# A change to a kernel

A Trainium2 kernel in raw Bass. Each change is traced through the code before it is run; then its result is given, and at the end why.

## The inputs

From the reference program:

~~~python
kernel_name = 'mk_macaron_d2_jaxref_r8_7617b0'
~~~

The reference program's inputs, by name, type and shape:

~~~text
L0_attn_x: float32 [4, 1024, 256]
L0_attn_wq: float32 [256, 256]
L0_attn_wk: float32 [256, 256]
L0_attn_wv: float32 [256, 256]
L0_attn_wo: float32 [256, 256]
L0_ffn_wq_gate: int32 [704, 256]
L0_ffn_s_gate: float32 [704]
L0_ffn_wq_up: int32 [704, 256]
L0_ffn_s_up: float32 [704]
L0_ffn_wq_down: int32 [256, 704]
L0_ffn_s_down: float32 [256]
L1_attn_W_qkv: float32 [256, 768]
L1_attn_W_o: float32 [256, 256]
L1_ffn_w_norm: float32 [256]
L1_ffn_w_router: float32 [256, 32]
L1_ffn_w_gate: float32 [32, 256, 176]
L1_ffn_w_up: float32 [32, 256, 176]
L1_ffn_w_down: float32 [32, 176, 256]
L1_ffn_sw_gate: float32 [256, 704]
L1_ffn_sw_up: float32 [256, 704]
L1_ffn_sw_down: float32 [704, 256]
L1_ffn_w_shared_gate: float32 [256, 1]
~~~

## The kernel

This version passes the check below. Parts that the changes do not touch are left out, as marked.

~~~python
import itertools
from contextlib import ExitStack
import concourse.bass as bass
from concourse import mybir
import numpy as np
F32 = mybir.dt.float32
BF16 = mybir.dt.bfloat16
F16 = mybir.dt.float16
I32 = mybir.dt.int32
U32 = mybir.dt.uint32
ALU = mybir.AluOpType
ACT = mybir.ActivationFunctionType
AX = mybir.AxisListType
P = 128
B, T, D = 4, 1024, 256
NTOK = B * T
NT = NTOK // P
TPB = T // P
KC = D // P
NH, HD = 16, 16
FF = 704
FB = -(-FF // P)
NE, TOPK, CAP, EF = 32, 4, 128, 176
EH = EF // 2
DEEP = 4
CT = 4
NCH = NT // CT
CW = CT * P
SUMS = 16
TRASH = P
# ... lines 31 to 37 left out
START = 1
CONST = {}
_at = 0
for _name, _w in (("ident", P), ("tri", P), ("mask_qk", P), ("mask_kq", P), ("expert", NE),
                  ("iota", P), ("token_hi", NT), ("token_lo", NT), ("spare", 1), ("rows", NH * T // 2), ("turns", 2 * T)):
# ... lines 43 to 48 left out
def constants():
# ... lines 50 to 59 left out
    token = p[:, None] + P * np.arange(NT)[None, :]
# ... lines 61 to 66 left out
    for _ in range(3):
        part = (rest.view(np.uint32) & np.uint32(0xFFFF0000)).view(np.float32)
        parts.append(part)
# ... lines 70 to 72 left out
    rows[6:9] = np.repeat(P * (np.arange(TPB) - TPB // 2), P)
    rows[9:12] = np.tile(p, TPB)
# ... lines 75 to 85 left out
class Core:
    def __init__(self, nc, ctx, dram):
        self.nc, self.dram, self.sems = nc, dram, []
        def sb(name, shape, dt=F32):
            return ctx.enter_context(nc.sbuf_tensor(name, shape, dt))
        self.x = sb("x", [P, NT, D])
        self.mv = sb("mv", [P, NT, 2])
        self.rstd = sb("rstd", [P, NT])
# ... lines 94 to 99 stand in the diff
        self.cdT = ctx.enter_context(self.nc.sbuf_tensor("cdT", [P, FB, D], F16))
        self.hscale = ctx.enter_context(self.nc.sbuf_tensor("hscale", [P, FB, 2], F32))
        self.oscale = ctx.enter_context(self.nc.sbuf_tensor("oscale", [P, D], F32))
        self.wqkvT = ctx.enter_context(self.nc.sbuf_tensor("wqkvT", [P, KC, 3 * D], F32))
        self.woT = ctx.enter_context(self.nc.sbuf_tensor("woT", [P, KC, D], F32))
    def second_weights(self, ctx):
        self.wgT = ctx.enter_context(self.nc.sbuf_tensor("wgT", [P, KC, FF], F32))
        self.wuT = ctx.enter_context(self.nc.sbuf_tensor("wuT", [P, KC, FF], F32))
        self.wdT = ctx.enter_context(self.nc.sbuf_tensor("wdT", [P, FB, D], F32))
    def clear_semaphores(self):
# ... lines 110 to 125 stand in the diff
        core.sems.append(semaphore)
        return semaphore
    return sb, ps, sem
def prepare_phase(core):
    nc, dram = core.nc, core.dram
    with ExitStack() as ctx:
        sb, ps, sem = scope(core, ctx)
# ... lines 133 to 141 left out
        bn = sb("p_bn", [P, NT, 6])
# ... lines 143 to 147 left out
        r_in, scaled, bned = sem("p_r_in"), sem("p_scaled"), sem("p_bned")
        tp = [ps(f"p_tp{i}", [P, 4, P]) for i in range(4)]
        c_in, q_in, s_in, w_in, x_in = sem("p_c_in"), sem("p_q_in"), sem("p_s_in", 0), sem("p_w_in"), [sem(f"p_x_in{b}") for b in range(B)]
        deq, turned, kept, stat = sem("p_deq"), sem("p_turned"), sem("p_kept"), sem("p_stat")
        jobs = []
        for q, (src, dst) in enumerate(((fg, core.cgT), (fu, core.cuT))):
            for kc in range(KC):
                for j in range(FB):
                    jobs.append((src[0:hid(j), j, kc * P:(kc + 1) * P], hid(j), P,
                                 dst[:, kc, j * P:j * P + hid(j)]))
        for j in range(FB):
            for kc in range(KC):
                jobs.append((fd[:, kc, j * P:j * P + hid(j)], P, hid(j), core.cdT[0:hid(j), j, kc * P:(kc + 1) * P]))
        nq = len(jobs)
        for w in range(4):
            dst = core.wqkvT if w < 3 else core.woT
            off = w * D if w < 3 else 0
            for kc in range(KC):
                for m in range(KC):
                    jobs.append((wn[:, w, m, kc * P:(kc + 1) * P], P, P,
# ... lines 168 to 170 left out
        with nc.Block() as block:
# ... lines 172 to 192 left out
            def _(act):
                for b in range(B):
                    act.dma_start(core.x[:, b * TPB:(b + 1) * TPB, :],
# ... lines 196 to 203 left out
            def _(dve):
                nc.vector.memset(core.eps[:, 0:1], LN_EPS)
                nc.vector.memset(core.eps[:, 1:2], RMS_EPS)
                dve.wait_ge(c_in, START + 16)
                nc.vector.tensor_copy(core.ident_b[:], core.const("ident"))
                for t in range(NT):
                    if t % TPB == 0:
                        dve.wait_ge(x_in[t // TPB], START + 16)
                    nc.vector.bn_stats(bn[:, t, :], core.x[:, t, :]).then_inc(bned, 1)
# ... lines 213 to 241 left out
                nc.vector.reciprocal(inv[:], top[:]).then_inc(scaled, 1)
# ... lines 243 to 246 left out
                for t in range(NT):
                    dve.wait_ge(bned, START + t + 1)
                    nc.vector.bn_aggr(core.mv[:, t, :], bn[:, t, :])
# ... lines 250 to 264 left out
def ffn0_phase(core, tag):
    nc = core.nc
    with ExitStack() as ctx:
        sb, ps, sem = scope(core, ctx)
# ... lines 269 to 273 left out
        silu2_s = sem(tag + "silu2")
# ... lines 275 to 278 left out
        hh_ready, hl_ready, out_s = sem(tag + "hh_s"), sem(tag + "hl_s"), sem(tag + "out_s")
        bn = sb(tag + "bn", [P, CT, 6])
# ... lines 281 to 284 left out
        meaned = sem(tag + "meaned")
        tp = ps(tag + "tp", [P, 2, KC, 2 * P])
        gate = ps(tag + "gate", [P, 2, CW])
        up = ps(tag + "up", [P, 2, CW])
        down = ps(tag + "down", [P, 2, 512])
        root, scales = sem(tag + "root"), sem(tag + "scales")
        normed, turned, xh_ready, xT_ready = (sem(tag + n) for n in ("normed", "turned", "xh_ready", "xT_ready"))
        gu_ready, silu_ready, h_ready = sem(tag + "gu"), sem(tag + "silu_s"), sem(tag + "h")
        down_ready, x_done, stats = sem(tag + "down_s"), sem(tag + "x_done"), sem(tag + "stats")
        ident = core.const("ident")
        nc.all_engine_barrier()
        with nc.Block() as block:
            def every(eng, chunk):
                chunk(0, 0, 2)
                with eng.Fori(0, (NCH - 4) // 2) as it:
                    for n in range(2):
                        chunk(it * 2 + n + 1, 1 - n, 2)
                for c in range(NCH - 3, NCH):
                    chunk(c, c % 2, NCH - 1 - c)
            @block.tensor
            def _(pe):
# ... lines 306 to 315 left out
                def gate_up(c, s, j):
# ... lines 317 to 321 left out
                    for w, acc in ((core.cgT, gate), (core.cuT, up)):
                        for k in range(KC):
                            for part in (xh, xl):
                                last = nc.tensor.matmul(acc[0:r, j % 2, :], w[:, k, j * P:j * P + r], part[:, s, k, :],
# ... lines 326 to 346 left out
                for i in range(CT):
                    down_proj(NCH - 1, 1, i)
            @block.gpsimd
            def _(pool):
                def add(c, i):
                    t = c * CT + i
                    pool.wait_ge(out_s, START + t + 1)
                    nc.gpsimd.tensor_tensor(at(core.x, t), out[:, i % 2, :], at(core.x, t), ALU.add).then_inc(x_done, 1)
# ... lines 355 to 362 left out
                for i in range(CT):
                    add(NCH - 1, i)
            @block.scalar
            def _(act):
                nc.scalar.activation(core.rstd[:], core.mv[:, :, 1], ACT.Sqrt, bias=core.eps[:, 0:1]).then_inc(root, 1)
# ... lines 368 to 382 left out
                def chunk(c, s, ahead):
                    for j in range(FB):
                        tanh(c, j)
                        if j:
                            upper_part(c, s, j - 1)
                        if j == 3 and ahead:
                            keep_xT(c + 1, 1 - s)
# ... lines 390 to 395 stand in the diff
                nc.vector.reciprocal(core.rstd[:], core.rstd[:]).then_inc(scales, 1)
                dve.wait_ge(scales, START + 1)
                nc.vector.tensor_scalar(core.rstd[:], core.rstd[:], LIFT, None, ALU.mult).then_inc(scales, 1)
                dve.wait_ge(scales, START + 2)
                def means(c):
# ... lines 401 to 407 left out
                def normalise(c, i):
# ... lines 409 to 413 left out
                    nc.vector.tensor_scalar(xn[:, i, :], at(core.x, t), mean[:, i:i + 1],
                                            col(core.rstd, t), ALU.subtract, ALU.mult).then_inc(normed, 1)
# ... lines 416 to 430 left out
                def residual(c, i):
                    t = c * CT + i
                    dve.wait_ge(down_ready, START + t + 1)
                    dve.wait_ge(x_done, START + c * CT + max(i - 1, 0))
                    nc.vector.tensor_tensor(out[:, i % 2, :], down[:, i % 2, 0:D], core.oscale[:], ALU.mult).then_inc(out_s, 1)
                def statistics(c, i):
                    dve.wait_ge(scales, START + 1)
                    dve.wait_ge(x_done, START + c * CT + i + 1)
                    nc.vector.bn_stats(bn[:, i, :], at(core.x, c * CT + i)).then_inc(stats, 1)
                def aggregate(c):
                    dve.wait_ge(stats, START + c * (CT + 1) + CT)
                    nc.vector.memset(carrier[:], 0.0)
                    for i in range(CT):
                        last = nc.vector.bn_aggr(mv4[:, i, :], bn[:, i, :])
                    last.then_inc(stats, 1)
                    dve.wait_ge(stats, START + (c + 1) * (CT + 1))
                    nc.vector.tensor_copy(core.mv[:, bass.ds(c * CT, CT), :], mv4[:])
# ... lines 448 to 472 left out
                every(dve, chunk)
                for i in range(CT):
                    residual(NCH - 1, i)
                for i in range(CT):
                    statistics(NCH - 1, i)
# ... lines 478 to 483 stand in the diff
    VALS = 2
    XW = D + NE
    XG = 2 * DEEP
    ROWS = 4
    STEPS = 17
    LAG = 3
    acc = dram["acc"]
    slots = [(c, j) for c in range(NCH) for j in range(FB)] + [(NCH, j) for j in range(CT + 1)]
    FIRST = NS * FB + 3
# ... lines 493 to 506 stand in the diff
        return max((m for m in range(n) if acc_bank(m) == acc_bank(n)), default=-1)
# ... lines 508 to 514 stand in the diff
        silu2 = sb(tag + "silu2", [P, 2, CW])
        hT = sb(tag + "hT", [P, 2, FB, CW])
        wn = sb(tag + "wn", [P, KC])
        wr = sb(tag + "wr", [P, KC, NR])
        both = sb(tag + "both", [P, NT])
        keep = sb(tag + "keep", [P, NT])
        shift = sb(tag + "shift", [P, NT])
        tmp = sb(tag + "tmp", [P, NT])
        zero = sb(tag + "zero", [P, XW])
# ... lines 524 to 529 left out
        hgate = sb(tag + "hgate", [P, NT])
# ... lines 531 to 537 left out
        before_ = sb(tag + "before", [P, RT + 1, NE], BF16)
        pos = sb(tag + "pos", [P, RT, TOPK])
        vals = sb(tag + "vals", [P, NT, VALS], BF16)
# ... lines 541 to 545 left out
        wgu = sb(tag + "wgu", [P, DEEP, KC, 2 * EF])
        wd = sb(tag + "wd", [EH, DEEP, 2, D])
        xg = sb(tag + "xg", [P, XG, XW])
        xgT = sb(tag + "xgT", [P, 2, KC, P])
        e_silu = sb(tag + "e_silu", [P, 2, EF])
        e_silu2 = sb(tag + "e_silu2", [P, 2, EF])
# ... lines 552 to 558 stand in the diff
        ranks = bank[:, 5, 0:RT * NE].rearrange("p (i e) -> p i e", i=RT)
        table = bank[:, 7, 0:VALS * NE].rearrange("p (v e) -> p v e", v=VALS)
        e_dn, e_ht, e_gu, e_tp = bank[:, 5, 0:D], bank[0:EH, 1, 0:D], bank[:, 6, 0:2 * EF], bank[:, 7, 0:D]
        names = ("w_in s_in zeroed root1 root2 scales setup cleared normed turned xT_kept logit_s lg_kept shifted exp_s gated route "
                 "masked ranked ranks_used pos_s chosen marked spotted tabled index_s gu silu_s silu2_s h_s down_s scaled x_done "
                 "e_turned xgT_s e_gu_s e_silu_s e_silu2_s e_h_s h_turned hT_s dn_s y_s posted finished stats aggregated sent")
        (w_in, s_in, zeroed, root1, root2, scales, setup, cleared, normed, turned, xT_kept, logit_s, lg_kept, shifted, exp_s, gated, route,
         masked, ranked, ranks_used, pos_s, chosen, marked, spotted, tabled, index_s, gu_ready, silu_ready, silu2_s, h_ready, down_ready, scaled,
         x_done, e_turned, xgT_s, e_gu_s, e_silu_s, e_silu2_s, e_h_s, h_turned, hT_s, dn_s, y_s, posted, finished, stats, aggregated,
         sent) = (sem(tag + n) for n in names.split())
        xn_sent = [sem(f"{tag}xn_sent{s}") for s in range(2)]
        back = [sem(f"{tag}back{s}") for s in range(ROWS)]
        w_slot = [sem(f"{tag}w_slot{s}") for s in range(DEEP)]
        gathered = [sem(f"{tag}gathered{s}", 0) for s in range(XG)]
        added = sem(tag + "added", 0)
        ident = core.const("ident")
        nc.all_engine_barrier()
        with nc.Block() as block:
            @block.sync
            def _(sp):
# ... lines 579 to 600 left out
                def rows_of(tensor, q):
                    return tensor[q * CW:(q + 1) * CW, :].rearrange("(i p) d -> p i d", p=P)
                def fetch(q):
                    if q >= ROWS:
                        sp.wait_ge(finished, START + q - ROWS + 1)
# ... lines 606 to 613 stand in the diff
                    send_xn(r)
                for e in range(DEEP, NE):
                    weights(e)
                sp.wait_ge(added, 16 * NE)
                for q in range(ROWS):
                    fetch(q)
                for q in range(NCH):
                    if final:
                        sp.wait_ge(finished, START + q + 1)
                        sp.dma_start(rows_of(dram["out"], q), core.x[:, q * CT:(q + 1) * CT, :]).then_inc(sent, 16)
                    if q + ROWS < NCH:
                        fetch(q + ROWS)
                if final:
                    sp.wait_ge(sent, START + 16 * NCH)
            @block.gpsimd
            def _(pool):
                def gather(e):
                    s = e % XG
                    if e >= XG:
                        pool.wait_ge(y_s, START + e - XG + 1)
# ... lines 634 to 637 left out
                def add(e):
                    pool.wait_ge(y_s, START + e + 1)
                    if e:
                        pool.wait_ge(added, 16 * e)
                    pool.sem_inc(posted, 1)
# ... lines 643 to 649 stand in the diff
                for e in range(DEEP):
                    gather(e)
                for n in range(NE + LAG):
                    if n + DEEP < NE:
                        gather(n + DEEP)
                    if n >= LAG:
                        add(n - LAG)
                pool.wait_ge(added, 16 * NE)
            @block.tensor
            def _(pe):
                def turn(r, p):
                    q = r * (RT // 2) + p
                    pe.wait_ge(normed, START + r * RT + 2 * p + 2)
                    if r:
                        pe.wait_ge(xT_kept, START + q)
                    out = (bank[:, 6, :] if r else bank[:, p, :]).rearrange("p (k c) -> p k c", k=KC)
                    for i in range(2):
                        for k in range(KC):
                            last = nc.tensor.transpose(out[:, k, i * P:(i + 1) * P], xn[:, r % 2, 2 * p + i, k * P:(k + 1) * P], ident)
                    last.then_inc(turned, 1)
                def route_logits(r):
                    pe.wait_ge(xT_kept, START + (r + 1) * RT // 2)
                    if r:
                        pe.wait_ge(ranks_used, START + r)
                    for i in range(RT):
                        for k in range(KC):
                            last = nc.tensor.matmul(logits[:, i, :], xT[:, k, (r * RT + i) * P:(r * RT + i + 1) * P], wr[:, k, :],
                                                    start=(k == 0), stop=(k == KC - 1))
                    last.then_inc(logit_s, 1)
# ... lines 679 to 684 left out
                def enter(r, i):
                    pe.wait_ge(spotted, START + r * 2 + i // (RT // 2) + 1)
                    pe.wait_ge(marked, START + r + 1)
                    for k in range(TOPK):
                        last = nc.tensor.matmul(bank[:, 7, 0:VALS * NE], spots[:, i, k, :], marks[:, i, k].rearrange("p v e -> p (v e)"),
                                                start=(r == 0 and i == 0 and k == 0), stop=(r == NS - 1 and i == RT - 1 and k == TOPK - 1))
                    last.then_inc(tabled, 1)
                def gate_up(c, j):
                    n, r = c * FB + j, hid(j)
                    if prior(n) >= 0:
                        pe.wait_ge(h_ready, START + prior(n) + 1)
# ... lines 696 to 702 stand in the diff
                                                    start=(k == 0), stop=(k == KC - 1))
                    last.then_inc(gu_ready, 1)
                def down_proj(c, i):
                    t = c * CT + i
# ... lines 707 to 713 stand in the diff
                                                core.wdT[0:r, j, :], start=(j == 0), stop=(j == FB - 1))
                    last.then_inc(down_ready, 1)
                def expert_gate_up(e):
                    s = e % DEEP
                    pe.wait_ge(xgT_s, START + e + 1)
# ... lines 719 to 740 left out
                def expert_down(e):
                    pe.wait_ge(hT_s, START + e + 1)
                    if e:
                        pe.wait_ge(y_s, START + e)
# ... lines 745 to 753 left out
                    if n < NE:
                        expert_turn(n)
                    if 0 <= n - 3 < NE:
                        expert_down(n - 3)
                pe.wait_ge(s_in, START + 48)
# ... lines 759 to 771 stand in the diff
                    if j in (2, 3) and 0 < c < NS:
                        for i in range(RT // 2):
                            enter(c - 1, (j - 2) * (RT // 2) + i)
                    if j == 1 and c == NS:
                        for i in range(RT):
# ... lines 777 to 779 left out
                    if c < NS - 1 and j >= 2:
# ... lines 781 to 784 left out
            def _(act):
                nc.scalar.activation(core.rstd[:], core.mv[:, :, 1], ACT.Sqrt, bias=core.eps[:, 0:1]).then_inc(root1, 1)
                act.wait_ge(scales, START + 3)
                nc.scalar.activation(both[:], tmp[:], ACT.Sqrt, bias=core.eps[:, 1:2]).then_inc(root2, 1)
                act.wait_ge(s_in, START + 48)
                def keep_xT(r, p):
                    q = r * (RT // 2) + p
                    act.wait_ge(turned, START + q + 1)
                    out = (bank[:, 6, :] if r else bank[:, p, :]).rearrange("p (k c) -> p k c", k=KC)
                    for k in range(KC):
                        last = nc.scalar.activation(xT[:, k, 2 * q * P:2 * (q + 1) * P], out[:, k, :], ACT.Copy, scale=wn[:, k:k + 1])
                    last.then_inc(xT_kept, 1)
                def route_exps(r):
                    act.wait_ge(lg_kept, START + r + 1)
                    nc.scalar.activation(hgate[:, r * RT:(r + 1) * RT], lg[:, :, NE], ACT.Exp, scale=-1.0).then_inc(exp_s, 1)
                    act.wait_ge(shifted, START + r + 1)
                    nc.scalar.activation(prob[:], prob[:], ACT.Exp).then_inc(exp_s, 1)
                def tanh(c, j):
# ... lines 803 to 806 left out
                    nc.scalar.activation(silu[0:r, j % 2, :], bank[0:r, acc_bank(n), :], ACT.Tanh, scale=0.5).then_inc(silu_ready, 1)
                def scale_x(c, i):
                    t = c * CT + i
                    nc.scalar.activation(core.x[:, t, :], core.x[:, t, :], ACT.Identity, scale=keep[:, t:t + 1],
                                         bias=shift[:, t:t + 1]).then_inc(scaled, 1)
# ... lines 812 to 834 left out
                for c, j in slots:
                    if c < NCH:
                        tanh(c, j)
                    if j == 1 and c < NS:
                        route_exps(c)
                    if c == 0 and j == 0:
                        act.wait_ge(scales, START + 8)
                    if c < NCH and j >= 2:
                        act.wait_ge(normed, START + (c + 1) * CT)
                        scale_x(c, j - 2)
                    if c < NS - 1 and j >= 2:
# ... lines 846 to 851 stand in the diff
                def scale_step(instruction):
                    nonlocal steps
                    steps += 1
                    instruction.then_inc(scales, 1)
                    dve.wait_ge(scales, START + steps)
                dve.wait_ge(root1, START + 1)
                scale_step(nc.vector.reciprocal(core.rstd[:], core.rstd[:]))
                scale_step(nc.vector.tensor_tensor(tmp[:], core.rstd[:], core.mv[:, :, 1], ALU.mult))
                scale_step(nc.vector.tensor_tensor(tmp[:], tmp[:], core.rstd[:], ALU.mult))
# ... lines 861 to 864 left out
                scale_step(nc.vector.reciprocal(both[:], both[:]))
                scale_step(nc.vector.tensor_tensor(both[:], both[:], core.rstd[:], ALU.mult))
                def normalise(r, i):
# ... lines 868 to 871 left out
                    nc.vector.tensor_scalar(xn[:, r % 2, i, 0:D], core.x[:, t, :], core.mv[:, t, 0:1], both[:, t:t + 1],
                                            ALU.subtract, ALU.mult).then_inc(normed, 1)
                def hidden(c, j):
# ... lines 875 to 878 left out
                    nc.vector.scalar_tensor_tensor(out=silu2[0:r, j % 2, :], in0=silu[0:r, j % 2, :], scalar=1.0,
                                                   in1=bank[0:r, acc_bank(n), :], op0=ALU.add, op1=ALU.mult).then_inc(silu2_s, 1)
                    dve.wait_ge(silu2_s, START + n + 1)
                    nc.vector.tensor_tensor(hT[0:r, c % 2, j, :], silu2[0:r, j % 2, :], bank[0:r, 2 + acc_bank(n), :], ALU.mult).then_inc(h_ready, 1)
                def residual(c, i):
# ... lines 884 to 886 left out
                    nc.vector.scalar_tensor_tensor(out=core.x[:, t, :], in0=bank[:, down_bank(c, i), 0:D], scalar=hgate[:, t:t + 1],
                                                   in1=core.x[:, t, :], op0=ALU.mult, op1=ALU.add).then_inc(x_done, 1)
# ... lines 889 to 894 left out
                def shift_logits(r):
# ... lines 896 to 901 left out
                    nc.vector.tensor_tensor(prob[:], lg[:, :, 0:NE], spread(lmax[:], 2, NE), ALU.subtract).then_inc(shifted, 1)
                def choose(r):
# ... lines 904 to 907 left out
                    link(r, nc.vector.reciprocal(total[:], total[:]))
                    link(r, nc.vector.tensor_tensor(prob[:], prob[:], spread(total[:], 2, NE), ALU.mult))
# ... lines 910 to 913 left out
                    nc.vector.reciprocal(mine, mine)
# ... lines 915 to 918 left out
                def count_experts(r):
                    link(r, nc.vector.tensor_copy(topf[:], topi[:, :, 0:TOPK]))
                    expert = spread(spread(core.const("expert"), 1, TOPK), 1, RT)
                    link(r, nc.vector.tensor_tensor(hot[:], expert, spread(topf[:], 3, NE), ALU.is_equal))
# ... lines 923 to 930 left out
                def locate(r):
                    dve.wait_ge(ranked, START + r + 1)
                    nc.vector.tensor_tensor(hotr[:], hot[:], spread(ranks, 2, TOPK), ALU.mult).then_inc(ranks_used, 1)
                    if r:
                        dve.wait_ge(tabled, START + r * RT)
                    own = spread(vals[:, r * RT:(r + 1) * RT, :], 3, NE)
                    for k in range(TOPK):
                        last = nc.vector.tensor_tensor(marks[:, :, k], spread(hot[:, :, k, :], 2, VALS), own, ALU.mult)
# ... lines 939 to 941 left out
                def spot(r, half):
# ... lines 943 to 945 left out
                    for i in range(half * (RT // 2), (half + 1) * (RT // 2)):
                        last = nc.vector.tensor_tensor(spots[:, i], spread(core.const("iota"), 1, TOPK), spread(pos[:, i, :], 2, CAP),
                                                       ALU.is_equal)
                    last.then_inc(spotted, 1)
                def list_experts():
                    dve.wait_ge(tabled, START + NS * RT)
# ... lines 952 to 958 left out
                def expert_step(n):
# ... lines 960 to 968 left out
                    e = n - LAG
                    if 0 <= e < NE:
                        dve.wait_ge(dn_s, START + e + 1)
                        if e > 1:
                            dve.wait_ge(added, 16 * (e - 1))
                        nc.vector.tensor_scalar(ys[:, e % 2, :], e_dn, xg[:, e % XG, D + e:D + e + 1], 0.25, ALU.mult, ALU.mult).then_inc(y_s, 1)
                def finish(q):
                    tiles = core.x[:, q * CT:(q + 1) * CT, :]
# ... lines 977 to 983 stand in the diff
                        last.then_inc(stats, 1)
                for i in range(RT):
                    normalise(0, i)
                nc.vector.memset(zero[:], 0.0).then_inc(cleared, 1)
                scale_step(nc.vector.tensor_scalar(keep[:], core.rstd[:], 0.5, 1.0, ALU.mult, ALU.add))
                scale_step(nc.vector.tensor_tensor(shift[:], core.rstd[:], core.mv[:, :, 0], ALU.mult))
# ... lines 990 to 993 left out
                for c, j in slots:
                    if c < NCH:
# ... lines 996 to 998 left out
                    if c < NS:
# ... lines 1000 to 1009 left out
                    if c < NS - 1 and 1 <= j <= 4:
                        for i in range(2):
                            normalise(c + 1, 2 * (j - 1) + i)
                    if 0 < c < NS and j in (0, 1):
                        spot(c - 1, j)
                    if c == NS - 1 and j == 5:
                        spot(c, 0)
                    if c == NS and j == 0:
                        spot(c - 1, 1)
                    if c == NS and j == 2:
                        list_experts()
                    for n in per_slot.get((c, j), ()):
                        expert_step(n)
# ... lines 1023 to 1030 stand in the diff
    shape = list(u.shape)
    shape[axis] = n
# ... lines 1033 to 1038 stand in the diff
    NG = NH // GH
    BG = B * NG
    HALF = 512
    QH = T // HALF
    KPH = HALF // P
    VS = HD + 1
    SB = 3
    NJ = 8
    units = [(h, kt, max(0, kt - KPH * h) * P if second else 0)
             for h in range(QH) for kt in range(KPH * (h + 1) if second else TPB)]
    U = len(units)
    chunks = [(j, qt, kh, min(HALF, (qt + 1) * P - kh * HALF) if second else HALF)
              for j in range(GH) for qt in range(TPB) for kh in range(2)
              if not second or (qt + 1) * P > kh * HALF]
# ... lines 1053 to 1070 left out
    for G in range(BG):
        b, g = G // NG, G % NG
        if g == 0:
# ... lines 1074 to 1077 left out
            if b + 1 < B:
                for k in range(4):
                    beside[G, 2 * k].append(("tokens", b + 1, k))
                    beside[unit_of("value", b + 1, k)].append(("value", b + 1, k))
                for n in range(NJ):
                    beside[unit_of("proj", b + 1, n)].append(("proj", b + 1, n))
# ... lines 1084 to 1088 left out
    order = opening + [x for G in range(BG) for u in range(U) for x in beside[G, u]] + closing
    place = {x: n for n, x in enumerate(order)}
    by_act = ("tokens", "proj", "value", "turn_o")
    n_act = list(itertools.accumulate(x[0] in by_act for x in order))
    def freed_at(x):
# ... lines 1094 to 1100 stand in the diff
        Z = sb(tag + "Z", [P, 2, HALF])
        R = sb(tag + "R", [P, HALF])
        parts = sb(tag + "parts", [P, 4, 3, HALF], BF16)
        QT = sb(tag + "QT", [WM, NH, T], BF16)
        KT = sb(tag + "KT", [WM, NH, T], BF16)
        V = sb(tag + "V", [P, TPB, NH, HD])
        Vg = sb(tag + "Vg", [P, NG, TPB, GH * VS + VW - VS])
        E = sb(tag + "E", [P, 2, GH, HALF])
        Ysb = sb(tag + "Ysb", [P, 2, HALF])
        rden = sb(tag + "rden", [P, 2, KPH, GH])
        mx = sb(tag + "mx", [P, GH, TPB, 2])
        m = sb(tag + "m", [P, GH, TPB])
        mrest = sb(tag + "mrest", [P, GH, TPB])
        mparts = sb(tag + "mparts", [P, GH, 3, TPB], BF16)
# ... lines 1115 to 1122 stand in the diff
            core.wqkvT = sb(tag + "wqkvT", [P, KC, 3 * D])
            core.woT = sb(tag + "woT", [P, KC, D])
        bank = ps(tag + "bank", [P, 8, HALF])
        ident, ident_b = core.const("ident"), core.ident_b
        names = ("w_in t_in root scales ones masked normed filled freed_dve freed_act shuffled roped roped_dve "
                 "high rest mid split_s parted parted_dve rows_in v_group m_step mT_kept m_rows scored exps pv y_kept y_step stats aggregated")
# ... lines 1129 to 1134 stand in the diff
            return (E[:, 0, n, :], E[:, 1, n, :]) if b == 0 and n < 4 else (Z[:, n % 2, :], R[:])
        def slot(x):
            return bank[:, 5 + place[x] % SB, :]
        nc.all_engine_barrier()
        with nc.Block() as block:
            @block.sync
            def _(sp):
# ... lines 1142 to 1144 left out
                if second:
# ... lines 1146 to 1171 left out
                def rows(G):
                    sp.wait_ge(mT_kept, START + G + 1)
                    for j in range(GH):
                        dst = QT[W:WM, G % NG * GH + j, :].rearrange("r (q c) -> r q c", c=P)
                        sp.dma_start(dst, mT[j * 3 * TPB:(j + 1) * 3 * TPB, :]).then_inc(m_rows, 16)
# ... lines 1177 to 1186 left out
                for b in range(1, B):
                    for n in range(NJ):
                        G, u = unit_of("proj", b, n)
                        todo.append((G * U + u + 4, write, (b, n)))
                    for g in range(NG):
                        G, u = unit_of("proj", b, 3 if g < 2 else 7)
                        todo.append((max(G * U + u + 5, ((b - 1) * NG + g + 1) * U), load, (b, g)))
                for _, step, which in sorted(todo, key=lambda x: x[0]):
                    step(*which)
            @block.gpsimd
            def _(pool):
                def split(b, n):
# ... lines 1199 to 1202 left out
                    if second:
# ... lines 1204 to 1232 left out
                if not second:
# ... lines 1234 to 1249 left out
            def _(pe):
                def fill(x):
# ... lines 1252 to 1255 left out
                    if kind == "chunk":
                        G, (j, qt, kh, w) = x[1] // C, chunks[x[1] % C]
                        b, h = G // NG, G % NG * GH + j
                        if x[1] == 0 and second:
# ... lines 1260 to 1263 left out
                        diag = second and qt * P < kh * HALF + w <= (qt + 1) * P
# ... lines 1265 to 1268 left out
                    elif kind == "turn_m":
                        pe.wait_ge(m_step, START + (x[1] + 1) * 5)
                        last = nc.tensor.transpose(out[0:GH * 3 * TPB].bitcast(BF16)[:, 0:P],
# ... lines 1272 to 1276 left out
                    elif kind == "tokens":
                        pe.wait_ge(normed, START + x[1] * TPB + 2 * x[2] + 2)
# ... lines 1279 to 1309 left out
                def score_pair(G, u, pair):
# ... lines 1311 to 1313 left out
                    for j in (2 * pair, 2 * pair + 1):
                        h = G % NG * GH + j
                        out = bank[:, j, c0:HALF]
                        diag = second and kt >= KPH * half
# ... lines 1318 to 1322 left out
                def pv_unit(G, u):
                    half, kt, c0 = units[u]
                    first, final = u == 0 or units[u - 1][0] != half, u == U - 1 or units[u + 1][0] != half
# ... lines 1326 to 1330 left out
                    for j in range(GH):
                        last = nc.tensor.matmul(bank[VW * j:VW * (j + 1), 4, c0:HALF], Vg[:, G % NG, kt, VS * j:VS * j + VW],
                                                E[:, u % 2, j, c0:HALF], start=first, stop=final, tile_position=(0, VW * j))
                    last.then_inc(pv, 1)
                if second:
# ... lines 1336 to 1338 left out
                if not second:
# ... lines 1340 to 1352 left out
                            pv_unit(G - 1, U - 1)
                        for x in beside[G, u][2:]:
                            fill(x)
                pv_unit(BG - 1, U - 1)
                for x in closing:
# ... lines 1358 to 1364 stand in the diff
                        return
                    act.wait_ge(filled, START + place[x] + 1)
                    if kind == "tokens":
                        dst = xT[:, :, 2 * x[2] * P:2 * (x[2] + 1) * P]
                        last = nc.scalar.activation(dst, out.rearrange("p (k c) -> p k c", k=KC), ACT.Copy)
# ... lines 1370 to 1383 left out
                def exp_pair(G, u, pair):
# ... lines 1385 to 1388 left out
                    nc.scalar.activation(E[:, u % 2, 2 * pair:2 * pair + 2, c0:HALF], bank[:, 2 * pair:2 * pair + 2, c0:HALF],
                                         ACT.Exp).then_inc(exps, 1)
                def keep_y(G, half):
# ... lines 1392 to 1395 left out
                    nc.scalar.activation(Ysb[:, half, :], bank[:, 4, :], ACT.Copy).then_inc(y_kept, 1)
                def cast(n):
                    if second:
# ... lines 1399 to 1405 left out
                for x in opening:
                    take(x)
                    if x == ("proj", 0, 3):
                        cast(0)
                        for n in range(4):
# ... lines 1411 to 1416 stand in the diff
                        for x in beside[G, u][0:1]:
                            take(x)
                        exp_pair(G, u, 1)
                        if u == 0 and G:
                            keep_y(G - 1, 1)
                        if u and units[u][0] != units[u - 1][0]:
                            keep_y(G, 0)
                        for x in beside[G, u][1:]:
                            take(x)
# ... lines 1426 to 1435 stand in the diff
                    if i >= 4:
                        dve.wait_ge(filled, START + place["tokens", b, (i - 4) // 2] + 1)
                    nc.vector.tensor_scalar(xn[:, i % 4, :], core.x[:, t, :], core.mv[:, t, 0:1], core.rstd[:, t:t + 1],
                                            ALU.subtract, ALU.mult).then_inc(normed, 1)
                def shuffle(b, n):
                    if second:
# ... lines 1442 to 1449 left out
                def turned(n):
                    z, r = staged(0, n)
                    if second:
# ... lines 1453 to 1479 left out
                def take(x):
# ... lines 1481 to 1487 left out
                    elif kind == "turn_m":
                        dve.wait_ge(m_rows, START + x[1] * GH * 16)
                        nc.vector.tensor_copy(mT[:], out[0:GH * 3 * TPB].bitcast(BF16)[:, 0:P]).then_inc(mT_kept, 1)
                        dve.wait_ge(mT_kept, START + x[1] + 1)
                        dve.sem_inc(freed_dve, 1)
                    elif kind == "turn_y":
# ... lines 1494 to 1498 left out
                        nc.vector.reciprocal(rden[:, half], z[:, :, :, HD]).then_inc(y_step, 1)
                        dve.wait_ge(y_step, START + G * 2 + half + 1)
                        dst = y[:, half * KPH:(half + 1) * KPH, g * GH * HD:(g + 1) * GH * HD].rearrange("p i (j d) -> p i j d", d=HD)
                        nc.vector.tensor_tensor(dst, z[:, :, :, 0:HD], spread(rden[:, half], 3, HD), ALU.mult).then_inc(freed_dve, 1)
                    else:
                        b, n = x[1], x[2]
                        tiles = core.x[:, b * TPB + 2 * n:b * TPB + 2 * n + 2, :]
# ... lines 1506 to 1511 left out
                def statistics(b, n):
                    dve.wait_ge(freed_dve, freed_at(("out", b, n)))
                    for i in range(2):
                        nc.vector.bn_stats(bn8[:, 2 * n + i, :], core.x[:, b * TPB + 2 * n + i, :]).then_inc(stats, 1)
                def aggregate(b):
                    dve.wait_ge(stats, START + (b + 1) * TPB)
                    for i in range(TPB):
                        last = nc.vector.bn_aggr(core.mv[:, b * TPB + i, :], bn8[:, i, :])
                    last.then_inc(aggregated, 1)
                    dve.wait_ge(aggregated, START + b + 1)
                for i in range(TPB):
                    normalise(0, i)
                if second:
# ... lines 1525 to 1531 left out
                    turned(n)
                    if n:
                        middle(n - 1)
                    if n > 1:
                        lower(n - 2)
# ... lines 1537 to 1542 stand in the diff
                        shuffle(0, x[1] // 7)
                    if x == ("chunk", C - 1):
# ... lines 1545 to 1550 stand in the diff
                        if g == 0 and u < 4 and b + 1 < B:
                            normalise(b + 1, 2 * u)
                            normalise(b + 1, 2 * u + 1)
                        for x in beside[G, u]:
                            take(x)
                        for x in beside[G, u - 1] if u else beside[G - 1, U - 1] if G else ():
# ... lines 1557 to 1565 left out
def program(nc, dram):
    nc.disable_value_cache = True
    with ExitStack() as ctx:
        ctx.enter_context(nc.allow_non_contiguous_dma(reason="per-channel scales, once"))
        core = Core(nc, ctx, dram)
        dram["xn"] = nc.dram_tensor("normalised", (NTOK + TRASH, D + NE), F32, kind="Internal").ap()
        dram["acc"] = nc.dram_tensor("acc", (NTOK + TRASH, D), F32, kind="Internal").ap()
        dram["parts"] = nc.dram_tensor("parts", (B, 2, 3, D, T), BF16, kind="Internal").ap()
# ... lines 1574 to 1589 left out
def kernel(**inputs):
# ... lines 1591 to 1597 left out
    for name, a in arrays.items():
        dram[name[3:]] = nc.dram_tensor(name, a.shape, mybir.dt.from_np(a.dtype), kind="ExternalInput").ap()
    dram["out"] = nc.dram_tensor("out_0", OUT_SHAPE, F32, kind="ExternalOutput").ap()
# ... lines 1601 to 1603 left out
~~~

## The check

Each version is built for the chip and then run in the instruction-level simulator with its race detector on. The run must end, and the outputs must be finite and agree with the reference within bounds. A version can fail by a data race, a semaphore race, a deadlock, NaN or inf, wrong values, a read of memory that it has not written, or a refusal by the build. The simulator fills memory that was never written with NaN and refuses most reads of bytes that still belong to an earlier tile.

## Change 1, to the kernel above

~~~diff
--- before.py
+++ after.py
@@ -94,6 +94,7 @@
         self.consts = sb("consts", [P, NKEPT])
         self.ident_b = sb("ident_b", [P, P], BF16)
         self.eps = sb("eps", [P, 2])
+        self.rooted = sb("rooted", [P, 1])
     def first_weights(self, ctx):
         self.cgT = ctx.enter_context(self.nc.sbuf_tensor("cgT", [P, KC, FF], F16))
         self.cuT = ctx.enter_context(self.nc.sbuf_tensor("cuT", [P, KC, FF], F16))
@@ -110,16 +111,18 @@
         self.nc.clear_and_free_semaphores(self.sems)
         self.nc.all_engine_barrier()
         self.sems = []
+    def want_root(self):
+        self.nc.scalar.activation(self.rooted[:], self.eps[:, 0:1], ACT.Sqrt)
     def const(self, name):
         lo, hi = CONST[name]
         return self.consts[:, lo:hi]
-def scope(core, ctx):
+def scope(core, ctx, start=START):
     nc = core.nc
     def sb(name, shape, dt=F32):
         return ctx.enter_context(nc.sbuf_tensor(name, shape, dt))
     def ps(name, shape, dt=F32):
         return ctx.enter_context(nc.psum_tensor(name, shape, dt))
-    def sem(name, start=START):
+    def sem(name, start=start):
         semaphore = nc.alloc_semaphore(name=name)
         if start:
             nc.sync.sem_inc(semaphore, start)
@@ -390,6 +393,7 @@
                     upper_part(c, s, FB - 1)
                 keep_xT(0, 0)
                 every(act, chunk)
+                core.want_root()
             @block.vector
             def _(dve):
                 dve.wait_ge(root, START + 1)
@@ -478,6 +482,7 @@
                 aggregate(NCH - 1)
 def mixture_phase(core, tag, load, final):
     nc, dram = core.nc, core.dram
+    START = 0
     NR = NE + 1
     RT = 8
     NS = NT // RT
@@ -493,14 +498,12 @@
     per_slot = {}
     step, n = 0, FIRST
     while step < NE + LAG:
-        k = min(2 + n % 2, NE + LAG - step)
+        k = min(2, NE + LAG - step)
         per_slot[slots[n]] = range(step, step + k)
         step, n = step + k, n + 1
     LAST = n - 1
-    finishes = {}
-    for q in range(NCH):
-        finishes.setdefault(max(n + 3 + q // 2, (q + 1) * FB + CT), []).append(q)
-    finishes = {slots[n]: qs for n, qs in finishes.items()}
+    finishes = {slots[n]: qs for n, qs in ((len(slots) - 6, (0,)), (len(slots) - 5, (1,)), (len(slots) - 4, (2,)),
+                                           (len(slots) - 3, (3,)), (len(slots) - 2, (4,)), (len(slots) - 1, (5, 6, 7)))}
     def acc_bank(n):
         return 0 if FIRST <= n <= LAST else n % 2
     def prior(n):
@@ -508,7 +511,7 @@
     def down_bank(c, i):
         return 4 + i % 2 if c == NCH - 1 else 4
     with ExitStack() as ctx:
-        sb, ps, sem = scope(core, ctx)
+        sb, ps, sem = scope(core, ctx, START)
         xn = sb(tag + "xn", [P, 2, RT, XW])
         xT = sb(tag + "xT", [P, KC, NTOK])
         silu = sb(tag + "silu", [P, 2, CW])
@@ -552,7 +555,7 @@
         e_h = sb(tag + "e_h", [P, 2, EF])
         e_hT = sb(tag + "e_hT", [EH, 2, 2, P])
         ys = sb(tag + "ys", [P, 2, D])
-        bn = sb(tag + "bn", [P, NT, 6])
+        bn = sb(tag + "bn", [P, TPB, 6])
         back_in = xn[:].rearrange("p s i d -> p (s i d)")[:, 0:ROWS * CT * D].rearrange("p (q i d) -> p q i d", q=ROWS, i=CT)
         bank = ps(tag + "bank", [P, 8, 512])
         logits = bank[:, 5, 0:RT * NR].rearrange("p (i e) -> p i e", i=RT)
@@ -606,8 +609,7 @@
                     sp.dma_start(back_in[:, q % ROWS], rows_of(acc, q)).then_inc(back[q % ROWS], 16)
                 sp.wait_ge(cleared, START + 1)
                 sp.dma_start(dram["xn"][NTOK:NTOK + TRASH, :], zero[:]).then_inc(zeroed, 16)
-                for q in range(NT + 1):
-                    sp.dma_start(acc[q * P:(q + 1) * P, :], zero[:, 0:D]).then_inc(zeroed, 16)
+                sp.dma_start(acc.rearrange("(q p) d -> p q d", p=P), spread(zero[:, 0:D], 1, NT + 1)).then_inc(zeroed, 16)
                 for e in range(DEEP):
                     weights(e)
                 for r in range(NS):
@@ -643,7 +645,7 @@
                     nc.gpsimd.indirect_dma_start(out=acc, out_offset=bass.IndirectOffsetOnAxis(ap=index[:, e:e + 1], axis=0),
                                                  in_=ys[:, e % 2, :], in_offset=None, compute_op=ALU.add,
                                                  bounds_check=NTOK + TRASH - 1, oob_is_err=True).then_inc(added, 16)
-                pool.wait_ge(zeroed, START + 16 * (NT + 2))
+                pool.wait_ge(zeroed, START + 16 * 2)
                 for s in range(2):
                     pool.wait_ge(xn_sent[s], START + 16 * (NS // 2))
                 pool.wait_ge(index_s, START + 3)
@@ -696,7 +698,7 @@
                     if n > LAST and acc_bank(n):
                         pe.wait_ge(hT_s, START + NE)
                     if j == 0:
-                        pe.wait_ge(xT_kept, START + max((c + 1) * CT // 2, RT // 2))
+                        pe.wait_ge(xT_kept, START + (c + 1) * CT // 2)
                     for w, out in ((core.wgT, bank[:, acc_bank(n), :]), (core.wuT, bank[:, 2 + acc_bank(n), :])):
                         for k in range(KC):
                             last = nc.tensor.matmul(out[0:r, :], w[:, k, j * P:j * P + r], xT[:, k, c * CW:(c + 1) * CW],
@@ -707,7 +709,9 @@
                     if i == 0:
                         pe.wait_ge(h_ready, START + (c + 1) * FB)
                     if t:
-                        pe.wait_ge(x_done, START + t - (1 if down_bank(c, i) != down_bank(c, i - 1) and i else 0))
+                        pe.wait_ge(x_done, START + t - (1 if i and down_bank(c, i) != down_bank(c, i - 1) else 0))
+                    if down_bank(c, i) == 5:
+                        pe.wait_ge(y_s, START + NE)
                     for j in range(FB):
                         r = hid(j)
                         last = nc.tensor.matmul(bank[:, down_bank(c, i), 0:D], hT[0:r, c % 2, j, i * P:(i + 1) * P],
@@ -759,13 +763,12 @@
                 pe.wait_ge(setup, START + 1)
                 for p in range(RT // 2):
                     turn(0, p)
-                route_logits(0)
                 if load:
                     pe.wait_ge(w_in, START + 64)
                 for c, j in slots:
                     if c < NCH:
                         gate_up(c, j)
-                    if j == 0 and 0 < c < NS:
+                    if j == 0 and c < NS:
                         route_logits(c)
                     if j == 4 and c < NS:
                         rank(c)
@@ -846,6 +849,8 @@
                         keep_xT(c + 1, j - 2)
                     for n in per_slot.get((c, j), ()):
                         expert_step(n)
+                if not final:
+                    core.want_root()
             @block.vector
             def _(dve):
                 steps = 0
@@ -977,7 +982,7 @@
                     dve.wait_ge(back[q % ROWS], START + 16 * (q // ROWS + 1))
                     dve.wait_ge(x_done, START + (q + 1) * CT)
                     nc.vector.tensor_tensor(tiles, tiles, back_in[:, q % ROWS], ALU.add).then_inc(finished, 1)
-                    if not final:
+                    if q < TPB // CT and not final:
                         dve.wait_ge(finished, START + q + 1)
                         for i in range(CT):
                             last = nc.vector.bn_stats(bn[:, q * CT + i, :], core.x[:, q * CT + i, :])
@@ -1023,8 +1028,8 @@
                     for q in finishes.get((c, j), ()):
                         finish(q)
                 if not final:
-                    dve.wait_ge(stats, START + NCH)
-                    for t in range(NT):
+                    dve.wait_ge(stats, START + TPB // CT)
+                    for t in range(TPB):
                         nc.vector.bn_aggr(core.mv[:, t, :], bn[:, t, :])
 def spread(ap, axis, n):
     u = ap.unsqueeze(axis)
@@ -1033,6 +1038,7 @@
     return u.to_broadcast(shape)
 def attention_phase(core, tag, second):
     nc, dram = core.nc, core.dram
+    START = 0
     W = 6 * HD + (6 if second else 0)
     WM = W + 3
     GH = 4
@@ -1094,7 +1100,7 @@
         n = place[x]
         return START + (n_act[n] if x[0] in by_act else n + 1 - n_act[n])
     with ExitStack() as ctx:
-        sb, ps, sem = scope(core, ctx)
+        sb, ps, sem = scope(core, ctx, START)
         xn = sb(tag + "xn", [P, 4, D])
         y = sb(tag + "y", [P, TPB, D])
         xT = sb(tag + "xT", [P, KC, T])
@@ -1115,8 +1121,10 @@
         mT = sb(tag + "mT", [GH * 3 * TPB, P], BF16)
         yT = sb(tag + "yT", [P, 2, KC, 2 * P])
         bn8 = sb(tag + "bn8", [P, TPB, 6])
+        known = TPB if second else NT
         if second:
             masks = sb(tag + "masks", [P, 2, P], BF16)
+            bnr = sb(tag + "bnr", [P, NT - TPB, 6])
         else:
             turns = sb(tag + "turns", [P, 2, T])
         if second:
@@ -1129,6 +1137,8 @@
         (w_in, t_in, root, scales, ones, masked, normed, filled, freed_dve, freed_act, shuffled, roped, roped_dve,
          high, rest, mid, split_s, parted, parted_dve, rows_in, v_group, m_step, mT_kept, m_rows, scored, exps, pv, y_kept, y_step, stats,
          aggregated) = (sem(tag + n) for n in names.split())
+        if second:
+            stats_rest, known_rest, root_rest = (sem(tag + n) for n in ("stats_rest", "known_rest", "root_rest"))
         written = [sem(f"{tag}written{s}") for s in range(4)]
         loaded = [sem(f"{tag}loaded{g}") for g in range(NG)]
         def staged(b, n):
@@ -1358,7 +1368,7 @@
                     fill(x)
             @block.scalar
             def _(act):
-                nc.scalar.activation(core.rstd[:], core.mv[:, :, 1], ACT.Sqrt, bias=core.eps[:, 0:1]).then_inc(root, 1)
+                nc.scalar.activation(core.rstd[:, 0:known], core.mv[:, 0:known, 1], ACT.Sqrt, bias=core.eps[:, 0:1]).then_inc(root, 1)
                 def take(x):
                     kind, out = x[0], slot(x)
                     if kind not in by_act:
@@ -1411,6 +1421,9 @@
                             if n < 3:
                                 cast(n + 1)
                             cast_rest(n)
+                        if second:
+                            act.wait_ge(known_rest, START + 1)
+                            nc.scalar.activation(core.rstd[:, TPB:NT], core.mv[:, TPB:NT, 1], ACT.Sqrt, bias=core.eps[:, 0:1]).then_inc(root_rest, 1)
                 for G in range(BG):
                     for u in range(U):
                         exp_pair(G, u, 0)
@@ -1426,10 +1439,11 @@
                 keep_y(BG - 1, 1)
                 for x in closing:
                     take(x)
+                core.want_root()
             @block.vector
             def _(dve):
                 dve.wait_ge(root, START + 1)
-                nc.vector.reciprocal(core.rstd[:], core.rstd[:]).then_inc(scales, 1)
+                nc.vector.reciprocal(core.rstd[:, 0:known], core.rstd[:, 0:known]).then_inc(scales, 1)
                 dve.wait_ge(scales, START + 1)
                 def normalise(b, i):
                     t = b * TPB + i
@@ -1537,6 +1551,14 @@
                 middle(3)
                 lower(2)
                 lower(3)
+                if second:
+                    for t in range(TPB, NT):
+                        last = nc.vector.bn_stats(bnr[:, t - TPB, :], core.x[:, t, :])
+                    last.then_inc(stats_rest, 1)
+                    dve.wait_ge(stats_rest, START + 1)
+                    for t in range(TPB, NT):
+                        last = nc.vector.bn_aggr(core.mv[:, t, :], bnr[:, t - TPB, :])
+                    last.then_inc(known_rest, 1)
                 for x in opening:
                     take(x)
                     if x in (("chunk", 28), ("chunk", 35), ("chunk", 42), ("chunk", 49)):
@@ -1545,6 +1567,10 @@
                         maxima(0)
                 for G in range(BG):
                     b, g = G // NG, G % NG
+                    if second and G == 0:
+                        dve.wait_ge(root_rest, START + 1)
+                        nc.vector.reciprocal(core.rstd[:, TPB:NT], core.rstd[:, TPB:NT]).then_inc(scales, 1)
+                        dve.wait_ge(scales, START + 2)
                     for u in range(U):
                         if u == m_unit and G + 1 < BG:
                             maxima(G + 1)
~~~

### Trace

1. Hunks in order.
- `rooted` [P,1] is added to `Core`, with `want_root` (ScalarE Sqrt of `eps[:, 0:1]`). `scope` takes a start.
- `want_root` is called at the end of ScalarE's stream in ffn0, in mixture when not final, and in attention.
- Mixture: local `START = 0`; `k = min(2, ...)`; literal `finishes`; `bn` shrinks to TPB tiles; one broadcast DMA zeroes `acc`; the pool wait becomes `START + 16 * 2`.
- Mixture PE: `gate_up` waits `xT_kept` at `(c + 1) * CT // 2`; `down_proj` gains `y_s` for bank 5; `route_logits(0)` moves behind `gate_up(0, 0)`.
- Mixture DVE: statistics cover q < 2 only, and `bn_aggr` covers TPB tiles.
- Attention: `START = 0`, `known`, `bnr`, three semaphores, and a split rstd.

2. START. `scope(core, ctx, START)` passes 0, so `sem` skips its `sem_inc`. Both phases shadow the name, so each printed wait in them also counts from 0. Does any closure mix bases? `freed_at` and the engine bodies sit inside the function that assigns the local. `added` and `gathered` already began at 0. Nothing disagrees.

3. `want_root`. `eps` is written by DVE memsets in prepare, and ffn0 starts with `nc.all_engine_barrier()`. `rooted` is written only by ScalarE and read by no printed line. Sqrt with a [P,1] input is legal there. Closed.

4. Slots. NT=32, NS=4, FB=6, NCH=8, so `slots` has 53 entries and FIRST=27. 35 steps at two each take 18 slots, 27 to 44, so LAST=44. `acc_bank` is 0 for 27..44, which keeps bank 1 (`e_ht`) free for the experts. n=45 uses bank 1 and waits `hT_s` at 32; the last expert step is in slot 44, earlier on every queue. Its `prior` is 25, whose `h_ready` wait is long met. Closed.

5. Finishes. They fall at 47:(0), 48:(1), 49:(2), 50:(3), 51:(4), 52:(5,6,7). Each waits `x_done` at (q+1)*4. Can `fetch` starve one? fetch(0..3) follow `added` at 512, and fetch(4) waits `finished` 1. q=5 needs fetch(5), which waits `finished` 2, met at slot 48. q=7 needs `finished` 4, met at slot 50. No cycle appears there. The residual calls are in lines left out.

6. Zeroing. `acc` has 33*128 rows; viewed as p q d it is [128,33,256]. The source is `zero[:, 0:D]` unsqueezed and broadcast to the same shape. The Trainium skill allows a source to repeat, and each destination element is named once. Two DMAs raise `zeroed` to 32, and the pool waits for 32, the full total. Descriptors number about 33*128/16 = 264 per engine, far below 65,535. Closed.

7. `down_proj`. For c=7 odd i uses bank 5, formerly `e_dn`. The new `y_s` at 32 orders PE after the last DVE read of `e_dn`, issued by slot 44. The rewritten `x_done` condition has the same value as before. No deadlock: the experts do not depend on chunk 7's down projection.

8. Opening of the mixture PE stream. PE issues `turn(0, p)` for p=0..3. With r=0, `out` is `bank[:, p, :]`, so the transposes land in banks 0, 1, 2 and 3. ScalarE's `keep_xT(0, p)` reads `bank[:, p, :]` and raises `xT_kept` to p+1. Bank 2 is therefore released only when `xT_kept` reaches 3, and bank 3 at 4.

9. First `gate_up`: c=0, j=0, n=0. `prior(0)` is -1, so there is no `h_ready` wait. n > LAST is false. The wait is now `START + (0 + 1) * 4 // 2` = 2; it was max(2, 4) = 4. The matmuls write `bank[:, acc_bank(0), :]` = bank 0, then `bank[:, 2 + acc_bank(n), :]` = bank 2. Data check: they read `xT` columns 0..511, which pairs 0 and 1 supply, so a value of 2 covers the operand.

10. Does anything else hold bank 2 until `keep_xT(0, 2)` has read it? Formerly `route_logits(0)` also stood first, with `xT_kept` at 4; now the loop runs `gate_up(c, j)` before `route_logits(c)`. `turn(0, 3)` waits only `normed`, since `if r:` skips its `xT_kept` wait. `setup` precedes the turns. `w_in` and `s_in` concern weight loads. PE's own order places the up matmul after the transpose, but says nothing about ScalarE's read. So at `xT_kept` = 2, PE may write bank 2 while ScalarE reads it for `xT[:, k, 512:768]`. The Trainium skill says a TensorE write and a ScalarE read of one bank and quadrant together raise a collision, and semaphores must guard the bank. The pair is unordered.

11. Is `gate_up(0, 1)` also exposed? It writes banks 1 and 3. By then `route_logits(0)` has waited for `xT_kept` 4 on the same queue, so both are released. The hole is the up half of `gate_up(0, 0)` alone. For c=1 the wait is 4, and later turns use bank 6.

12. Logits 0 in bank 5, now later: DVE waits for it at j == 0, behind `hidden(0, 0)`, and ScalarE's `route_exps(0)` follows at j == 1; `gate_up(0, 0)` needs none of their routing results. No cycle in the printed lines.

13. Statistics. Finishes 0 and 1 raise `stats` once each, and the wait is for 2, with `bn` indices 0..7. `mv` tiles 8..31 stay stale until the second attention.

14. Second attention. ScalarE roots tiles 0..7. After `lower(3)` DVE fills `bnr` (24 tiles), waits `stats_rest`, writes `mv[:, 8:32]` and raises `known_rest`. ScalarE waits for it after its last cast and raises `root_rest`; DVE waits for that before the reciprocal and `scales` 2, ahead of `normalise(1, ...)`. The casts precede the ScalarE wait, so DVE can reach its producer. `bnr` costs 576 bytes per partition; the space total cannot be formed from printed lines.

15. Weighing. Most of the change traces clean. The weakened `xT_kept` wait, combined with the moved `route_logits(0)`, leaves PE's first up-projection write of bank 2 unordered with ScalarE's `keep_xT(0, 2)` read, in both mixture calls. The forecast is that the race detector reports this PSUM conflict first; overwritten `xT` values would be only its possible consequence.

Verdict before the run: it fails with a data race (chance of passing: 5 in 100).

### Result

The version failed with a data race.

~~~text
PsumBankConflict: PSUM bank conflict (core 0): PE WRITE(d4_bank) and the earlier Activation READ(d4_bank) both use PSUM bank 2, partitions 0-31, and nothing orders them: the earlier instruction is Activation instruction #898 and engine PE is only synchronized with Activation instructions through #896.
Prior Instruction I-20280 : ACT Activation out=[dt.float32@d4_xT_set+4608:[[8192, 128], [1, 256]]] in=[dt.float32@d4_bank_set+1280:[[4096, 128], [1, 256]], 0, dt.float32@d4_wn_set+1:[[2, 128], [1, 1]], 0] func=ActivationFunctionType.Copy  update:S[d4_xT_kept]++1
Current Instruction I-18844 :  PE Matmult out=[dt.float32@d4_bank_set+1024:[[4096, 128], [1, 512]]] in=[dt.float32@d4_xT_set:[[8192, 128], [1, 512]], dt.float32@wuT_set:[[1408, 128], [1, 128]]] start_tensor_calc=True stop_tensor_calc=False tile_size=(128, 128) tile_position=(0, 0) 
~~~

## Trying a fix

Step 10 found this fault: PE's write at `d4_bank_set+1024` with `wuT_set` is that up matmul, and Activation #898, reading +1280 into `d4_xT_set+4608`, is `keep_xT(0, 2)` with k=1. Its increment makes `xT_kept` 3, so the first wait must require 3; that keeps the earlier start.

~~~diff
--- before.py
+++ after.py
@@ -699,5 +699,5 @@
                         pe.wait_ge(hT_s, START + NE)
                     if j == 0:
-                        pe.wait_ge(xT_kept, START + (c + 1) * CT // 2)
+                        pe.wait_ge(xT_kept, START + max((c + 1) * CT // 2, RT // 2 - 1))
                     for w, out in ((core.wgT, bank[:, acc_bank(n), :]), (core.wuT, bank[:, 2 + acc_bank(n), :])):
                         for k in range(KC):
~~~

For c=0 the wait becomes 3, after the last ScalarE reads of banks 0 and 2. Bank 3 may still be read, but `gate_up(0, 0)` does not write it, and `route_logits(0)` waits for 4 before `gate_up(0, 1)`. Later chunks keep their counts. The producer precedes ScalarE's slot loop, so no cycle is likely. The remaining risk is a second fault behind this one, in the zeroing, the finishes or the left-out lines. Chance of passing: 87 in 100.

The patched version passed the check.

The pass confirms that a count of 3 orders `keep_xT(0, 2)` before the up matmul, though the patched version was not run on a chip. It cures the fault. "keeps the earlier start" holds against the old 4, but the change's 2 is given up. "must require 3" is too strong: the gate half needs only 2, and a wait for 3 just before the up matmuls would also do. "no cycle is likely" leaned on left-out lines.

## Why change 1 failed

The deciding rule is that the waits ahead of a matmul have to order it after other engines' earlier accesses to the banks it writes, as well as after the writes of the operands it reads. The PSUM page of the Trainium skill says a TensorE write against a ScalarE read of one bank and quadrant raises `PSUM_COLLISION`, and that the colliding reader mostly gets wrong data, so on a chip `xT` could be filled wrongly if the two overlap. Before the change, `max((c + 1) * CT // 2, RT // 2)` and the earlier `route_logits(0)` each supplied a count of 4.

The trace in hindsight. The forecast was right. Steps 8 to 10 decided it, and they hold: bank 2 needs `xT_kept` 3, the changed wait gives 2, and PE order says nothing about ScalarE's read. Recounted: 53 slots, LAST 44, `prior` of 45 is 25, `zeroed` 32, `bnr` 576 bytes.

"in both mixture calls" in step 15 rests on the left-out body of `program`; the message shows only `d4`. Steps 5 and 12 lean on left-out residual and routing lines. The patched version's pass settles, for the simulator, the doubts on zeroing, `finishes`, the START bases and the split rstd as parts of the whole, since the patch leaves them untouched; none was tested alone.

To carry over. When a semaphore wait is lowered to what a matmul's operands need, or work carrying a stronger wait moves behind it, check whether the old count also ordered another engine's accesses to the PSUM banks that the matmul writes, and whether some other wait still does.
